# Widening the routed token record from 132 to 144 words, with the padding cleared among the Pool engine's constants

A Trainium2 kernel in raw Bass, reviewed for correctness before it was run.

## The reference

~~~python
import numpy as np
import jax
import jax.numpy as jnp
def _softmax(x, axis=-1):
    return jax.nn.softmax(x, axis=axis)
def _gelu(x):
    return jax.nn.gelu(x, approximate=True)
def _silu(x):
    return jax.nn.silu(x)
def _sigmoid(x):
    return jax.nn.sigmoid(x)
def _layernorm(x, axis=-1, eps=1e-05):
    m = jnp.mean(x, axis=axis, keepdims=True)
    v = jnp.var(x, axis=axis, keepdims=True)
    return (x - m) / jnp.sqrt(v + eps)
def _scatter_add(tgt, idx, src, axis=0):
    return tgt.at[idx].add(src)
def _segment_sum(src, seg, n):
    return jax.ops.segment_sum(src, seg, n)
kernel_name = 'mk_flamingo_gated_d1_seqx_r8_8a0301'
def setup_inputs(seed: int=0):
    np.random.seed(seed)
    _w = jnp.asarray
    def _rec_inputs():
        import jax
        import jax.numpy as jnp
        _rk = jax.random.key(seed)
        x = -0.0002928 + 1 * jax.random.normal(jax.random.fold_in(_rk, 1), (128, 64, 128), jnp.float32)
        _lenS = 64 - jax.random.randint(jax.random.fold_in(_rk, 7), (128,), 0, max(1, 64 // 4) + 1, jnp.int32)
        _lenS2 = 64 - jax.random.randint(jax.random.fold_in(_rk, 8), (128,), 0, max(1, 64 // 4) + 1, jnp.int32)
        _ctx_1024P = jax.random.normal(jax.random.fold_in(_rk, 11), (128, 16, 128), jnp.float32)
        _ctx_1024c = jax.random.dirichlet(jax.random.fold_in(_rk, 511), 0.3 * jnp.ones((16,), jnp.float32), (128, 64))
        _ctx_1024t = jnp.einsum('bsk,bkd->bsd', _ctx_1024c, _ctx_1024P)
        _ctx_1024t = _ctx_1024t * jax.lax.rsqrt(jnp.mean(jnp.square(_ctx_1024t)) + 1e-12) * 0.953939
        ctx_1024 = -1.39393e-06 + 0.999914 * (_ctx_1024t + 0.3 * jax.random.normal(jax.random.fold_in(_rk, 611), (128, 64, 128), jnp.float32))
        _g = jax.random.normal(jax.random.fold_in(_rk, 9001), (2, 1), jnp.float32)
        _g = jnp.sign(_g) * jnp.maximum(jnp.abs(_g), 1.0) + (_g == 0) * 1.0
        g_xattn = _g[0]
        g_ffn = _g[1]
        return (x, ctx_1024, g_xattn, g_ffn)
    x, ctx_1024, g_xattn, g_ffn = _rec_inputs()
    def _L0_xattn_setup():
        import jax, jax.numpy as jnp
        import numpy as np
        D_MODEL = 128
        NUM_HEADS = 16
        D_K = D_MODEL // NUM_HEADS
        def _split_heads(x):
            B, S, _ = x.shape
            return x.reshape(B, S, NUM_HEADS, D_K).transpose(0, 2, 1, 3)
        key = jax.random.key(seed)
        ks = jax.random.split(key, 11)
        B, S = (2, 256)
        scale = 1.0 / np.sqrt(D_MODEL)
        inp = {'q': jax.random.normal(ks[0], (B, S, D_MODEL), jnp.float32), 'k': jax.random.normal(ks[1], (B, S, D_MODEL), jnp.float32), 'v': jax.random.normal(ks[2], (B, S, D_MODEL), jnp.float32), 'W_q': jax.random.normal(ks[3], (D_MODEL, D_MODEL), jnp.float32) * scale, 'b_q': jnp.zeros((D_MODEL,), jnp.float32), 'W_k': jax.random.normal(ks[4], (D_MODEL, D_MODEL), jnp.float32) * scale, 'b_k': jnp.zeros((D_MODEL,), jnp.float32), 'W_v': jax.random.normal(ks[5], (D_MODEL, D_MODEL), jnp.float32) * scale, 'b_v': jnp.zeros((D_MODEL,), jnp.float32), 'W_o': jax.random.normal(ks[6], (D_MODEL, D_MODEL), jnp.float32) * scale, 'b_o': jnp.zeros((D_MODEL,), jnp.float32)}
        return inp
    _L0_xattn_all = _L0_xattn_setup()
    _L0_xattn_in = {k: v for k, v in _L0_xattn_all.items() if k in ('W_q', 'b_q', 'W_k', 'b_k', 'W_v', 'b_v', 'W_o', 'b_o')}
    del _L0_xattn_all
    def _L0_ffn_setup():
        import jax, jax.numpy as jnp
        import numpy as np
        B, T, E, C, H, G = (2, 256, 8, 128, 256, 16)
        key = jax.random.key(seed)
        ks = jax.random.split(key, 7)
        return {'hidden_states': jax.random.normal(ks[0], (B, T, C), jnp.float32), 'w_red': jax.random.normal(ks[1], (C, G), jnp.float32) * 0.02, 'wg': jax.random.normal(ks[2], (E, G), jnp.float32), 'W1': jax.random.normal(ks[3], (E, C, H), jnp.float32) * 0.02, 'b1': jax.random.normal(ks[4], (E, H), jnp.float32) * 0.02, 'W2': jax.random.normal(ks[5], (E, H, C), jnp.float32) * 0.02, 'b2': jax.random.normal(ks[6], (E, C), jnp.float32) * 0.02}
    _L0_ffn_all = _L0_ffn_setup()
    _L0_ffn_in = {k: v for k, v in _L0_ffn_all.items() if k in ('w_red', 'wg', 'W1', 'b1', 'W2', 'b2')}
    del _L0_ffn_all
    return {'x': x, 'ctx_1024': ctx_1024, 'g_xattn': g_xattn, 'g_ffn': g_ffn, 'L0_xattn_W_q': _L0_xattn_in['W_q'], 'L0_xattn_b_q': _L0_xattn_in['b_q'], 'L0_xattn_W_k': _L0_xattn_in['W_k'], 'L0_xattn_b_k': _L0_xattn_in['b_k'], 'L0_xattn_W_v': _L0_xattn_in['W_v'], 'L0_xattn_b_v': _L0_xattn_in['b_v'], 'L0_xattn_W_o': _L0_xattn_in['W_o'], 'L0_xattn_b_o': _L0_xattn_in['b_o'], 'L0_ffn_w_red': _L0_ffn_in['w_red'], 'L0_ffn_wg': _L0_ffn_in['wg'], 'L0_ffn_W1': _L0_ffn_in['W1'], 'L0_ffn_b1': _L0_ffn_in['b1'], 'L0_ffn_W2': _L0_ffn_in['W2'], 'L0_ffn_b2': _L0_ffn_in['b2']}
def reference(x, ctx_1024, g_xattn, g_ffn, L0_xattn_W_q, L0_xattn_b_q, L0_xattn_W_k, L0_xattn_b_k, L0_xattn_W_v, L0_xattn_b_v, L0_xattn_W_o, L0_xattn_b_o, L0_ffn_w_red, L0_ffn_wg, L0_ffn_W1, L0_ffn_b1, L0_ffn_W2, L0_ffn_b2):
    import jax
    import jax.numpy as jnp
    def _L0_xattn_ref(q, k, v, W_q, b_q, W_k, b_k, W_v, b_v, W_o, b_o):
        import jax, jax.numpy as jnp
        import numpy as np
        D_MODEL = 128
        NUM_HEADS = 16
        D_K = D_MODEL // NUM_HEADS
        def _split_heads(x):
            B, S, _ = x.shape
            return x.reshape(B, S, NUM_HEADS, D_K).transpose(0, 2, 1, 3)
        qh = _split_heads(q @ W_q + b_q)
        kh = _split_heads(k @ W_k + b_k)
        vh = _split_heads(v @ W_v + b_v)
        scores = jnp.einsum('bhqd,bhkd->bhqk', qh, kh) / jnp.sqrt(jnp.asarray(D_K, qh.dtype))
        probs = jax.nn.softmax(scores, axis=-1)
        ctx = jnp.einsum('bhqk,bhkd->bhqd', probs, vh)
        B, H, S, Dk = ctx.shape
        out = ctx.transpose(0, 2, 1, 3).reshape(B, S, D_MODEL)
        return out @ W_o + b_o
    def _L0_ffn_ref(hidden_states, w_red, wg, W1, b1, W2, b2):
        import jax, jax.numpy as jnp
        import numpy as np
        B, T, E, C, H, G = (2, 256, 8, 128, 256, 16)
        b, t, c = hidden_states.shape
        x = hidden_states.reshape(-1, c)
        x_red = x @ w_red
        wg_n = wg / jnp.maximum(jnp.linalg.norm(wg, axis=1, keepdims=True), 0.0001)
        logits = x_red @ wg_n.T
        gates = jax.nn.softmax(logits, axis=1)
        scores = jnp.max(gates, axis=1)
        idx = jnp.argmax(gates, axis=1)
        h = jnp.einsum('nc,ech->neh', x, W1) + b1[None]
        h = jnp.take_along_axis(h, idx[:, None, None], axis=1)[:, 0, :]
        h = jax.nn.gelu(h, approximate=False)
        o = jnp.einsum('nh,ehc->nec', h, W2) + b2[None]
        o = jnp.take_along_axis(o, idx[:, None, None], axis=1)[:, 0, :]
        o = o * scores[:, None]
        return o.reshape(b, t, c)
    x = x + jnp.tanh(g_xattn[0]) * _L0_xattn_ref(_layernorm(x, axis=-1), ctx_1024, ctx_1024, L0_xattn_W_q, L0_xattn_b_q, L0_xattn_W_k, L0_xattn_b_k, L0_xattn_W_v, L0_xattn_b_v, L0_xattn_W_o, L0_xattn_b_o)
    x = x + jnp.tanh(g_ffn[0]) * _L0_ffn_ref(_layernorm(x, axis=-1), L0_ffn_w_red, L0_ffn_wg, L0_ffn_W1, L0_ffn_b1, L0_ffn_W2, L0_ffn_b2)
    return x
_drawn_inputs = setup_inputs
def setup_inputs(seed=0):
    import zlib
    import numpy as np
    out = dict(_drawn_inputs(seed))
    spreads = {'L0_xattn_b_q': (0.0, 0.447),
     'L0_xattn_b_k': (0.0, 0.8),
     'L0_xattn_b_v': (0.0, 0.1),
     'L0_xattn_b_o': (0.0, 0.1)}
    factors = {'L0_ffn_w_red': 8.0,
     'L0_ffn_wg': 8.0,
     'L0_ffn_W1': 8.0,
     'L0_ffn_b1': 8.0,
     'L0_ffn_W2': 8.0,
     'L0_ffn_b2': 8.0}
    for name, (base, spread) in spreads.items():
        noise = np.random.default_rng([zlib.crc32(name.encode()), seed]).standard_normal(out[name].shape)
        drawn = base * np.exp(spread * noise) if base else spread * noise
        out[name] = jnp.asarray(drawn.astype(out[name].dtype))
    for name, factor in factors.items():
        out[name] = (out[name] * factor).astype(out[name].dtype)
    return out
~~~

## The kernel before

This version passed the check below.

Parts that the change does not touch are left out, as marked.

~~~python
from contextlib import ExitStack
import concourse.bass as bass
from concourse import mybir
ALU = mybir.AluOpType
ACT = mybir.ActivationFunctionType
F32 = mybir.dt.float32
BF16 = mybir.dt.bfloat16
U32 = mybir.dt.uint32
I32 = mybir.dt.int32
AX_X = mybir.AxisListType.X
P = 128
D = 128
H = 16
DK = D // H
S = 64
B = 128
N = B * S
CU = 4
CT = CU * P
NC = N // CT
NU = N // P
RT = 4
HI = H // RT
EPS = 1e-5
ISC = float(DK) ** -0.5
NE = 8
GD = 16
HID = 256
HH = HID // P
NT = (N + NE * (P - 1)) // P
RW = D + 4
R_RSTD, R_MEAN, R_GATE, R_ID = D, D + 1, D + 2, D + 3
ROWS = N + P
NB = 10
LAG1, LAG2, LAGV, LAGO = 4, 10, 11, 12
GROUPS = [(0, 16), (16, 32), (32, 48), (48, 64)]
T1 = (GROUPS[-1][0] * P - NE * (P - 1)) // P
T2 = NT - T1
SLOTS = NU + LAGO + 2
def x1_slot(c):
    return CU * c + CU - 1 + LAGO
def gate_slots(c):
    first = x1_slot(c) + 1
    if c == NC - 1:
        return first, first, first, first + 1, first + 1
    if c == NC - 2:
        return first, first + 1, first + 2, first + 3, first + 3
    return first, first + 1, first + 2, first + 3, first + 5
def route_slot(g):
    return gate_slots(GROUPS[g][1] // CU - 1)[4] + 1
def count_slot(g):
    r = route_slot(g)
    return r + 3 if r + 3 < CU * NC else r + 1
def gated_block(nc, x, ctx_in, g_xattn, g_ffn, W_q, b_q, W_k, b_k, W_v, b_v, W_o, b_o, w_red, wg, W1, b1, W2, b2, out):
    es = ExitStack()
    with es:
        def sb(name, shape, dt=F32):
            return es.enter_context(nc.sbuf_tensor(name, shape, dt))
        def pb(name, shape, dt=F32):
            return es.enter_context(nc.psum_tensor(name, shape, dt))
        def sem(name):
            return es.enter_context(nc.semaphore(name))
        x_t = x.rearrange("(t two) s d -> (two s) t d", two=2)
        c_t = ctx_in.rearrange("(t two) s d -> (two s) t d", two=2)
        out_rows = out.rearrange("b s d -> (b s) d")
        records = nc.dram_tensor("records", [NE * ROWS + P, RW], F32, kind="Internal").ap()
        b2_parts = nc.dram_tensor("b2_parts", [3, NE * D], BF16, kind="Internal").ap()
        ident = sb("ident", [P, P])
        wq, wk, wv, wo = (sb(n, [P, D]) for n in ("wq", "wk", "wv", "wo"))
        wqp, wkp = sb("wqp", [P, D]), sb("wkp", [P, D])
        brow, browp = sb("brow", [1, 2, D]), sb("browp", [1, 2, D])
        one = sb("one", [1, 1])
        b16 = sb("b16", [P, 2])
        bvc, bvb = sb("bvc", [P, 1]), sb("bvb", [P, D])
        bo, tgbo = sb("bo", [P, D]), sb("tgbo", [P, D])
        gx, tg, gf, tgf = (sb(n, [P, 1]) for n in ("gx", "tg", "gf", "tgf"))
        wo4 = sb("wo4", [P, 2, 2, D])
        swap = sb("swap", [P, P])
        bmask = sb("bmask", [P, 2])
        kz = sb("kz", [P, 48])
        usum = sb("usum", [P, 8])
        usel = sb("usel", [P, CU, S], BF16)
        imask = sb("imask", [P, HI], BF16)
        mhalf = sb("mhalf", [P, CU])
        wred, wredT = sb("wred", [P, GD]), sb("wredT", [GD, P])
        wgs, wgn, wg2 = (sb(n, [NE, GD]) for n in ("wgs", "wgn", "wg2"))
        wgT = sb("wgT", [GD, NE])
        nrm = sb("nrm", [NE, 4])
        wmean = sb("wmean", [GD, 2])
        wc = sb("wc", [P, NE])
        w1 = sb("w1", [P, NE, HID])
        w2 = sb("w2", [P, NE, HH, D])
        w1l = sb("w1l", [P, NE, HID])
        bw = sb("bw", [P, 8])
        bhl = sb("bhl", [P, 3, 8], BF16)
        br = sb("br", [P, 2, 8])
        b2s = sb("b2s", [P, NE, D], BF16)
        pick = sb("pick", [P, P], BF16)
        tri, ones = sb("tri", [P, P], BF16), sb("ones", [P, P], BF16)
        XR = sb("XR", [P, NU, RW])
        X = XR[:, :, 0:D]
        XC = [sb(f"XC{i}", [P, CU, D]) for i in range(2)]
        C = [sb(f"C{i}", [P, CU, D]) for i in range(2)]
        st, mv = sb("st", [P, CU, 6]), sb("mv", [P, CU, 2])
        ve, rstd = sb("ve", [P, CU]), sb("rstd", [P, CU])
        gst, gmv = sb("gst", [P, CU, 6]), sb("gmv", [P, CU, 2])
        gve, grstd = sb("gve", [P, CU]), sb("grstd", [P, CU])
        xn = sb("xn", [P, CU, D])
        xT, cT, xgT = sb("xT", [P, CT]), sb("cT", [P, CT]), sb("xgT", [P, CT])
        Qf = sb("Qf", [P, CT])
        qb = [sb(f"qb{i}", [P, CT], BF16) for i in range(2)]
        kb = sb("kb", [P, CT], BF16)
        kT = [sb(f"kT{i}", [P, CT]) for i in range(3)]
        Kd = [sb(f"Kd{i}", [P, HI, CT], BF16) for i in range(2)]
        Qd = [sb(f"Qd{i}", [P, HI, CT]) for i in range(3)]
        V = [sb(f"V{i}", [P, CU, H, 32]) for i in range(3)]
        mx = [sb(f"mx{i}", [P, RT, P // RT]) for i in range(2)]
        mS = [sb(f"mS{i}", [P, P], BF16) for i in range(2)]
        MD = [sb(f"MD{i}", [P, HI, P], BF16) for i in range(2)]
        PT = [sb(f"PT{i}", [P, H, S]) for i in range(2)]
        rec = sb("rec", [P, P])
        OT = [sb(f"OT{i}", [P, P]) for i in range(2)]
        rank, ebase = sb("rank", [P, NE]), sb("ebase", [P, NE])
        base = [sb(f"base{i}", [P, NE]) for i in range(len(GROUPS))]
        lg = sb("lg", [P, NU, NE])
        oh = sb("oh", [P, NU, NE], BF16)
        pos = sb("pos", [P, NU], U32)
        gn = max(b - a for a, b in GROUPS)
        ex, ey, ky = (sb(n, [P, gn, NE]) for n in ("ex", "ey", "ky"))
        col = sb("col", [P, 6, gn])
        cnt = sb("cnt", [P, gn + 1, NE])
        blank = sb("blank", [P, RW])
        eid, row = sb("eid", [P, NT], I32), sb("row", [P, NT], I32)
        tile_i, tile_no = sb("tile_i", [P, T1], I32), sb("tile_no", [P, T1])
        cmpt = sb("cmpt", [P, T1, NE])
        rowf, rsum = sb("rowf", [P, T1]), sb("rsum", [P, T1])
        tl = sb("tl", [P, 10, NE])
        ti = sb("ti", [P, 2, NE], I32)
        edge = sb("edge", [P, NE + 1])
        bpos = sb("bpos", [P, NE], I32)
        rr = [sb(f"rr{i}", [P, RW]) for i in range(NB)]
        fo = [sb(f"fo{i}", [P, D]) for i in range(NB)]
        fx = [sb(f"fx{i}", [P, D]) for i in range(2)]
        fxT = [sb(f"fxT{i}", [P, P]) for i in range(2)]
        fg = [sb(f"fg{i}", [P, HID]) for i in range(2)]
        fgT = [sb(f"fgT{i}", [P, HH, P]) for i in range(2)]
        sc = pb("sc", [P, RT, 512])
        pv = pb("pv", [P, 512])
        m0, m1, m2 = (pb(n, [P, 512]) for n in ("m0", "m1", "m2"))
        x_in = [sem(f"x_in{i}") for i in range(2)]
        c_in = [sem(f"c_in{i}") for i in range(2)]
        qk_in, w_in = sem("qk_in"), sem("w_in")
        we_in, bp_out, bs_in, w1_in, w1_ok = (sem(n) for n in ("we_in", "bp_out", "bs_in", "w1_in", "w1_ok"))
        ident_ok, const_ok, zero_v, zero_p = sem("ident_ok"), sem("const_ok"), sem("zero_v"), sem("zero_p")
        pstep = sem("pstep")
        kz_ok, perm_ok, brow_ok, bvb_ok, sel_ok = (sem(n) for n in ("kz_ok", "perm_ok", "brow_ok", "bvb_ok", "sel_ok"))
        bcol_ps, b16_ok, tg_ok, bvo_ps, tgbo_ok = (sem(n) for n in ("bcol_ps", "b16_ok", "tg_ok", "bvo_ps", "tgbo_ok"))
        nrm_ok, wgn_ok, wred_ps, wgn_ps, wgT_ok, wc_ps, wc_ok = (
            sem(n) for n in ("nrm_ok", "wgn_ok", "wred_ps", "wgn_ps", "wgT_ok", "wc_ps", "wc_ok"))
        bhl_ok = sem("bhl_ok")
        chain = sem("chain")
        st_ok, mv_ok, ve_ok, rstd_ok, xn_ok, xb_ok = (
            sem(n) for n in ("st_ok", "mv_ok", "ve_ok", "rstd_ok", "xn_ok", "xb_ok"))
        xT_ps, cT_ps, xT_sb, cT_sb = (sem(n) for n in ("xT_ps", "cT_ps", "xT_sb", "cT_sb"))
        q_ps, k_ps, v_ps = (sem(n) for n in ("q_ps", "k_ps", "v_ps"))
        qb_ok, qf_ok, kb_ok, kT_ok, v_ok = (sem(n) for n in ("qb_ok", "qf_ok", "kb_ok", "kT_ok", "v_ok"))
        kd_in = [sem(f"kd_in{i}") for i in range(2)]
        qd_in = [sem(f"qd_in{i}") for i in range(3)]
        md_ok = sem("md_ok")
        imask_ok, swap_ok, swap_ps, wo4_ok = (sem(n) for n in ("imask_ok", "swap_ok", "swap_ps", "wo4_ok"))
        s1_ps, mx_ok, mT_ps, mS_ok, s2_ps, pt_ok = (sem(n) for n in ("s1_ps", "mx_ok", "mT_ps", "mS_ok", "s2_ps", "pt_ok"))
        pv_ps, rec_ok, ot_ok, x1_ok = (sem(n) for n in ("pv_ps", "rec_ok", "ot_ok", "x1_ok"))
        gst_ok, gmv_ok, g_stat, g_rstd, g_pay, g_tr, g_xT, g_lg, g_lgv = (
            sem(n) for n in ("gst_ok", "gmv_ok", "g_stat", "g_rstd", "g_pay", "g_tr", "g_xT", "g_lg", "g_lgv"))
        diff_ok, ex_ok, oh_ok, cnt_ps, cnt_rd, pos_ok, gate_ok = (
            sem(n) for n in ("diff_ok", "ex_ok", "oh_ok", "cnt_ps", "cnt_rd", "pos_ok", "gate_ok"))
        rec_out, fill_out, blank_out = sem("rec_out"), sem("fill_out"), sem("blank_out")
        eid_ok, row_ok, bpos_ok = sem("eid_ok"), sem("row_ok"), sem("bpos_ok")
        r_in = [sem(f"r_in{i}") for i in range(NB)]
        scat = [sem(f"scat{i}") for i in range(NB)]
        f_xn, f_tr, f_xT, f_h, f_g, f_gtr, f_gT, f_o, f_out = (
            sem(n) for n in ("f_xn", "f_tr", "f_xT", "f_h", "f_g", "f_gtr", "f_gT", "f_o", "f_out"))
        NQK, NWI, NWE = 4, 8, 1 + NE
        def pv_turn(k):
            return k - LAGV + 1
        def block_of(t, b):
            return slice(32 * t, 32 * t + 32), slice(S * b, S * b + S)
        def tokens(n, b):
            u = n % CU
            return slice(P * u + S * b, P * u + S * b + S)
        gate_tr, gate_lg, gate_st, gate_mv = {}, {}, {}, {}
        for c in range(NC):
            a, m, t, l0, l1 = gate_slots(c)
            gate_st.setdefault(a, []).append(c)
            gate_mv.setdefault(m, []).append(c)
            gate_tr.setdefault(t, []).append(c)
            gate_lg.setdefault(l0, []).append((c, 0))
            gate_lg.setdefault(l1, []).append((c, 1))
        route_at = {route_slot(g): g for g in range(len(GROUPS))}
        count_at = {count_slot(g): g for g in range(len(GROUPS))}
        sends = {10: (3, 3), 11: (3, 3), 12: (2, 2), 14: (3, 3), 15: (4, 6), 17: (0, 9), 18: (0, 7)}
        def gate_banks(c):
            return {NC - 1: (m0, m1, m0), NC - 2: (m2, m2, m1)}.get(c, (m2, m2, m2))
        f_bank = (pv, m2)
        LAST = len(GROUPS) - 1
        PHASE2 = 3
        SEND0 = 5
        def first_of_four(i):
            return (i if i < T1 else i - T1) % 4 == 0
        def four(i):
            return range(i, min(i + 4, T1 if i < T1 else NT))
        block = es.enter_context(nc.Block())
        @block.sync
        def _(sp):
            def load_x(c):
                sp.dma_start(XC[c % 2][:, :, :], x_t[:, CU * c:CU * c + CU]).then_inc(x_in[c % 2], 16)
            def load_c(c):
                sp.dma_start(C[c % 2][:, :, :], c_t[:, CU * c:CU * c + CU]).then_inc(c_in[c % 2], 16)
            load_x(0)
            load_c(0)
            load_x(1)
            load_c(1)
            def weights(s):
                for e in range(2 * s - 2, 2 * s):
                    if 1 <= s < 5:
                        sp.dma_start(w1[:, e], W1[e]).then_inc(w1_in, 16)
                        sp.dma_start(w1l[:, e], W1[e, D - 1:D, :].to_broadcast([P, HID])).then_inc(w1_in, 16)
                for e in range(2 * s - 10, 2 * s - 8):
                    if 5 <= s < 9:
                        sp.dma_start(w2[:, e], W2.rearrange("e (m p) c -> e p m c", m=HH)[e]).then_inc(we_in, 16)
                if s == 5:
                    sp.wait_ge(bhl_ok, 1)
                    for r in range(3):
                        sp.dma_start(b2_parts[r].rearrange("(p b) -> p b", b=8), bhl[:, r, :]).then_inc(bp_out, 16)
                if s == 7:
                    sp.wait_ge(bp_out, 16 * 3)
                    sp.wait_ge(const_ok, 1)
                    sp.dma_start(b2s[0:3, :, :].rearrange("p e c -> p (e c)"), b2_parts).then_inc(bs_in, 16)
                if s == 9:
                    sp.wait_ge(w1_ok, 2)
                    sp.dma_start(w1[D - 1:D, :, :], b1.rearrange("(o e) h -> o e h", o=1)).then_inc(bs_in, 16)
            for s in range(NC):
                if s + 2 < NC:
                    sp.wait_ge(xn_ok, s + 1)
                    sp.wait_ge(xb_ok, s + 1)
                    load_x(s + 2)
                    sp.wait_ge(cT_ps, s + 1)
                    load_c(s + 2)
                sp.wait_ge(kb_ok, s + 1)
                if s < 2:
                    sp.wait_ge(zero_v, s + 1)
                else:
                    sp.wait_ge(s1_ps, CU * (s - 1))
                for i in range(HI):
                    sp.dma_start(Kd[s % 2][i::HI, i, :], kb[i::HI, :]).then_inc(kd_in[s % 2], 16)
                sp.wait_ge(qf_ok, s + 1)
                if s < 3:
                    sp.wait_ge(zero_v, s + 3)
                else:
                    sp.wait_ge(s2_ps, CU * (s - 2))
                for i in range(HI):
                    sp.dma_start(Qd[s % 3][i::HI, i, :], Qf[i::HI, :]).then_inc(qd_in[s % 3], 16)
                weights(s)
            row_of = {}
            def record(i):
                q = i % NB
                if i >= NB:
                    sp.wait_ge(scat[q], 16 * (i // NB))
                if first_of_four(i):
                    row_of.update(zip(four(i), nc.values_load_multi_w_load_instructions(
                        row[0:1, four(i).start:four(i).stop], (mybir.EngineType.SP,), min_val=0, max_val=NE * ROWS,
                        skip_runtime_bounds_check_because="a count of rows, cut at the blank block's first")[1]))
                sp.dma_start(rr[q][:, :], records[bass.ds(row_of.pop(i), P), :]).then_inc(r_in[q], 16)
            sp.wait_ge(row_ok, 1)
            sp.wait_ge(rec_out, 16 * GROUPS[LAST][0])
            for i in range(T1):
                record(i)
                e = (i - NB) // 2
                if i == NB:
                    sp.wait_ge(bpos_ok, 1)
                if (i - NB) % 2 == 0 and 0 <= e < NE:
                    r = sp.value_load(bpos[0:1, e:e + 1], min_val=0, max_val=NE * ROWS)
                    sp.dma_start(records[bass.ds(r, P), :], blank[:, :]).then_inc(blank_out, 16)
            sp.wait_ge(fill_out, 16)
            sp.wait_ge(blank_out, 16 * NE)
            sp.wait_ge(rec_out, 16 * NU)
            sp.wait_ge(row_ok, 2)
            for i in range(T1, NT):
                record(i)
            for q in range(NB):
                sp.wait_ge(scat[q], 16 * ((NT - 1 - q) // NB + 1))
        @block.gpsimd
        def _(pool):
            nc.gpsimd.memset(one[:, :], 1.0)
            nc.gpsimd.memset(mhalf[:, :], -0.5)
            nc.gpsimd.memset(ident[:, :], 0.0).then_inc(pstep, 1)
            pool.wait_ge(pstep, 1)
            nc.gpsimd.affine_select(out=ident[:, :], in_=ident[:, :], compare_op=ALU.not_equal, fill=1.0, base=0,
                                    pattern=[[-1, P]], channel_multiplier=1).then_inc(ident_ok, 1)
            def norm(c):
                pool.wait_ge(ve_ok, c + 1)
                nc.gpsimd.tensor_tensor(rstd[:, :], ve[:, :], mhalf[:, :], ALU.pow).then_inc(rstd_ok, 1)
                pool.wait_ge(rstd_ok, c + 1)
                if c >= 1:
                    pool.wait_ge(xT_ps, c)
                for u in range(CU):
                    i = nc.gpsimd.tensor_scalar(xn[:, u, :], XC[c % 2][:, u, :], mv[:, u, 0:1], rstd[:, u:u + 1],
                                                ALU.subtract, ALU.mult)
                i.then_inc(xn_ok, 1)
                if c == 0:
                    pool.wait_ge(tgbo_ok, 1)
                nc.gpsimd.tensor_tensor(X[:, CU * c:CU * c + CU, :], XC[c % 2][:, :, :],
                                        tgbo[:, :].rearrange("p (o d) -> p o d", o=1).to_broadcast([P, CU, D]),
                                        ALU.add).then_inc(xb_ok, 1)
            def gate_norm(c):
                pool.wait_ge(g_stat, c + 1)
                nc.gpsimd.tensor_tensor(grstd[:, :], gve[:, :], mhalf[:, :], ALU.pow).then_inc(g_rstd, 1)
                pool.wait_ge(g_rstd, c + 1)
                nc.gpsimd.tensor_copy(XR[:, CU * c:CU * c + CU, R_MEAN], gmv[:, :, 0])
                nc.gpsimd.tensor_copy(XR[:, CU * c:CU * c + CU, R_RSTD], grstd[:, :]).then_inc(g_pay, 1)
            def fold_bias(half):
                pool.wait_ge(w1_in, 16 * 2 * NE)
                r = slice(NE // 2 * half, NE // 2 * half + NE // 2)
                nc.gpsimd.tensor_tensor(w1[:, r, :], w1[:, r, :], w1l[:, r, :], ALU.subtract).then_inc(w1_ok, 1)
            def send(first, last):
                for u in range(first, last):
                    for g in range(len(GROUPS)):
                        if u == GROUPS[g][0]:
                            pool.wait_ge(pos_ok, g + 1)
                            pool.wait_ge(gate_ok, g + 1)
                    nc.gpsimd.indirect_dma_start(out=records, out_offset=bass.IndirectOffsetOnAxis(ap=pos[:, u:u + 1], axis=0),
                                                 in_=XR[:, u, :], in_offset=None).then_inc(rec_out, 16)
            nc.gpsimd.memset(V[0][:, :, :, :], 0.0).then_inc(zero_p, 1)
            norm(0)
            pool.wait_ge(nrm_ok, 1)
            nc.gpsimd.tensor_tensor(nrm[:, 1:2], nrm[:, 0:1], nrm[:, 3:4], ALU.pow).then_inc(nrm_ok, 1)
            nc.gpsimd.memset(V[1][:, :, :, :], 0.0).then_inc(zero_p, 1)
            nc.gpsimd.memset(V[2][:, :, :, :], 0.0).then_inc(zero_p, 1)
            def constants():
                nc.gpsimd.memset(tri[:, :], 1.0)
                nc.gpsimd.memset(ones[:, :], 1.0)
                nc.gpsimd.memset(blank[:, :], 0.0)
                nc.gpsimd.memset(b2s[:, :, :].bitcast(U32), 0)
                nc.gpsimd.memset(pick[:, :].bitcast(U32), 0)
                for e in range(NE):
                    nc.gpsimd.memset(rank[:, e:e + 1], float(NE - e))
                    nc.gpsimd.memset(ebase[:, e:e + 1], float(ROWS * e))
                nc.gpsimd.iota(tile_i[:, :], pattern=[[1, T1]], base=0, channel_multiplier=0)
                nc.gpsimd.iota(pos[:, :].bitcast(I32), pattern=[[P, NU]], base=0, channel_multiplier=1).then_inc(pstep, 1)
                pool.wait_ge(pstep, 2)
                nc.gpsimd.affine_select(out=tri[:, :], in_=tri[:, :], compare_op=ALU.is_gt, fill=0.0, base=0,
                                        pattern=[[1, P]], channel_multiplier=-1)
                nc.gpsimd.memset(pick[0:3, :], 1.0)
                nc.gpsimd.tensor_copy(tile_no[:, :], tile_i[:, :])
                nc.gpsimd.tensor_copy(XR[:, :, R_ID].bitcast(I32), pos[:, :].bitcast(I32))
                nc.gpsimd.memset(blank[:, R_ID:R_ID + 1].bitcast(I32), N).then_inc(const_ok, 1)
                pool.wait_ge(const_ok, 1)
                pool.dma_start(records[NE * ROWS:NE * ROWS + P, :], blank[:, :]).then_inc(fill_out, 16)
            def spread(c):
                pool.wait_ge(mS_ok, c + 1)
                if c == 0:
                    pool.wait_ge(imask_ok, 1)
                if c >= 2:
                    pool.wait_ge(s2_ps, CU * (c - 1))
                nc.gpsimd.tensor_tensor(MD[c % 2][:, :, :],
                                        mS[c % 2][:, :].rearrange("p (o t) -> p o t", o=1).to_broadcast([P, HI, P]),
                                        imask[:, :].rearrange("p (i o) -> p i o", o=1).to_broadcast([P, HI, P]),
                                        ALU.mult).then_inc(md_ok, 1)
            sent = 0
            for s in range(NC + 4):
                if 2 <= s < NC + 2:
                    spread(s - 2)
                before, behind = sends.get(s, (0, 0))
                if before:
                    send(sent, sent + before)
                if s + 1 < NC:
                    norm(s + 1)
                if s == 1:
                    constants()
                if s >= 4:
                    gate_norm(s - 4)
                if 6 <= s < 8:
                    fold_bias(s - 6)
                send(sent + before, sent + before + behind)
                sent += before + behind
            for i in range(NT):
                q = i % NB
                pool.wait_ge(f_out, i + 1)
                nc.gpsimd.indirect_dma_start(
                    out=out_rows, out_offset=bass.IndirectOffsetOnAxis(ap=rr[q][:, R_ID:R_ID + 1].bitcast(U32), axis=0),
                    in_=fo[q][:, :], in_offset=None, bounds_check=N - 1, oob_is_err=False).then_inc(scat[q], 16)
                u = GROUPS[LAST][0] + i - SEND0
                if GROUPS[LAST][0] <= u < NU:
                    send(u, u + 1)
        @block.scalar
        def _(act):
            act.dma_start(wk[:, :], W_k).then_inc(qk_in, 16)
            act.dma_start(wq[:, :], W_q).then_inc(qk_in, 16)
            for i, b_ in enumerate((b_q, b_k)):
                act.dma_start(brow[:, i, :], b_.rearrange("(o n) -> o n", o=1)).then_inc(qk_in, 16)
            act.dma_start(wv[:, :], W_v).then_inc(w_in, 16)
            act.dma_start(wo[:, :], W_o).then_inc(w_in, 16)
            act.dma_start(gx[:, :], g_xattn.rearrange("(o n) -> o n", o=1).to_broadcast([P, 1])).then_inc(w_in, 16)
            act.dma_start(gf[:, :], g_ffn.rearrange("(o n) -> o n", o=1).to_broadcast([P, 1])).then_inc(w_in, 16)
            act.dma_start(bvc[:, :], b_v.rearrange("(n o) -> n o", o=1)).then_inc(w_in, 16)
            act.dma_start(bo[:, :], b_o.rearrange("(o n) -> o n", o=1).to_broadcast([P, D])).then_inc(w_in, 16)
            act.dma_start(wred[:, :], w_red).then_inc(w_in, 16)
            act.dma_start(wgs[:, :], wg).then_inc(w_in, 16)
            act.dma_start(bw[:, :], b2.rearrange("e (a b) -> (e a) b", b=8)).then_inc(we_in, 16)
            act.wait_ge(w_in, 16 * NWI)
            nc.scalar.activation(tg[:, :], gx[:, :], ACT.Tanh)
            nc.scalar.activation(tgf[:, :], gf[:, :], ACT.Tanh).then_inc(tg_ok, 1)
            act.wait_ge(bcol_ps, 1)
            nc.scalar.mul(b16[:, 0:1], m2[:, 0:1], ISC)
            nc.scalar.activation(b16[:, 1:2], m2[:, 1:2], ACT.Copy).then_inc(b16_ok, 1)
            act.wait_ge(b16_ok, 1)
            for k in range(SLOTS):
                s, j = k // CU, k % CU
                n = k - LAG2
                if 0 <= n < NU:
                    act.wait_ge(s2_ps, n + 1)
                    act.wait_ge(mx_ok, min(k - LAG1 + 1, NU))
                    if n >= 2:
                        act.wait_ge(pv_ps, pv_turn(n - 2 + LAGV))
                    nc.scalar.activation(PT[n % 2][:, :, :].rearrange("p (t i) q -> p t (i q)", t=RT), sc[:, :, 256:512],
                                         ACT.Exp).then_inc(pt_ok, 1)
                if j == 0 and s < NC:
                    act.wait_ge(xT_ps, s + 1)
                    if s >= 1:
                        act.wait_ge(q_ps, s)
                    nc.scalar.activation(xT[:, :], m0[:, :], ACT.Copy).then_inc(xT_sb, 1)
                    act.wait_ge(cT_ps, s + 1)
                    if s >= 1:
                        act.wait_ge(v_ps, s)
                    nc.scalar.activation(cT[:, :], m1[:, :], ACT.Copy).then_inc(cT_sb, 1)
                if j == 1 and s < NC:
                    act.wait_ge(k_ps, s + 1)
                    if s >= 1:
                        act.wait_ge(kd_in[(s - 1) % 2], 16 * HI * ((s - 1) // 2 + 1))
                    nc.scalar.activation(kb[:, :], m1[:, :], ACT.Identity, bias=b16[:, 1:2]).then_inc(kb_ok, 1)
                    if s >= 3:
                        act.wait_ge(s2_ps, CU * (s - 2))
                    nc.scalar.activation(kT[s % 3][:, :], m1[:, :], ACT.Identity, bias=b16[:, 1:2]).then_inc(kT_ok, 1)
                if j == 2 and s < NC:
                    act.wait_ge(q_ps, s + 1)
                    if s >= 2:
                        act.wait_ge(s1_ps, CU * (s - 1))
                    nc.scalar.activation(qb[s % 2][:, :], m0[:, :], ACT.Identity, bias=b16[:, 0:1], scale=ISC).then_inc(qb_ok, 1)
                    if s >= 1:
                        act.wait_ge(qd_in[(s - 1) % 3], 16 * HI * ((s - 1) // 3 + 1))
                    nc.scalar.activation(Qf[:, :], m0[:, :], ACT.Identity, bias=b16[:, 0:1], scale=ISC).then_inc(qf_ok, 1)
                for c in gate_tr.get(k, ()):
                    act.wait_ge(g_tr, c + 1)
                    if c >= 1:
                        act.wait_ge(g_lg, 2 * c)
                    nc.scalar.activation(xgT[:, :], gate_banks(c)[0][:, :], ACT.Copy).then_inc(g_xT, 1)
                if j == 3 and s < NC:
                    act.wait_ge(v_ps, s + 1)
                    if s < 3:
                        act.wait_ge(zero_p, s + 1)
                    else:
                        act.wait_ge(pv_ps, pv_turn(CU * (s - 3) + CU - 1 + LAGV))
                    for b in range(2):
                        r = slice(S * b, S * b + S)
                        i = nc.scalar.activation(V[s % 3][r, :, :, DK * b:DK * b + DK].rearrange("p u h d -> p (u h) d"),
                                                 m1[r, :].rearrange("p (a d) -> p a d", d=DK), ACT.Copy)
                    i.then_inc(v_ok, 1)
                if j == 0 and 2 <= s < NC + 2:
                    act.wait_ge(mT_ps, s - 1)
                    if s >= 4:
                        act.wait_ge(md_ok, s - 3)
                    nc.scalar.activation(mS[s % 2][:, :], m2[:, 0:P], ACT.Copy, scale=-1.0).then_inc(mS_ok, 1)
                for c, half in gate_lg.get(k, ()):
                    act.wait_ge(g_lg, 2 * c + half + 1)
                    u = CU * c + 2 * half
                    nc.scalar.activation(lg[:, u:u + 2, :].rearrange("p u e -> p (u e)"), gate_banks(c)[1 + half][:, 16 * half:16 * half + 16],
                                         ACT.Copy).then_inc(g_lgv, 1)
                if k - 1 in route_at:
                    g = route_at[k - 1]
                    m = GROUPS[g][1] - GROUPS[g][0]
                    act.wait_ge(diff_ok, g + 1)
                    nc.scalar.activation(ey[:, 0:m, :], ex[:, 0:m, :], ACT.Exp).then_inc(ex_ok, 1)
            def last_gate():
                m = GROUPS[LAST][1] - GROUPS[LAST][0]
                act.wait_ge(diff_ok, LAST + 1)
                nc.scalar.activation(ey[:, 0:m, :], ex[:, 0:m, :], ACT.Exp).then_inc(ex_ok, 1)
            for k in range(NT + 1):
                if k == 1:
                    last_gate()
                if k < NT:
                    act.wait_ge(f_tr, k + 1)
                    if k >= 2:
                        act.wait_ge(f_h, k - 1)
                    nc.scalar.activation(fxT[k % 2][:, :], sc[:, k % 2, 0:P], ACT.Copy).then_inc(f_xT, 1)
                if k >= 1:
                    i = k - 1
                    act.wait_ge(f_h, i + 1)
                    if i >= 2:
                        act.wait_ge(f_gtr, i - 1)
                    nc.scalar.activation(fg[i % 2][:, :], sc[:, 2 + i % 2, 0:HID], ACT.Gelu).then_inc(f_g, 1)
        @block.vector
        def _(dve):
            vc = [0]
            def link(i):
                vc[0] += 1
                i.then_inc(chain, 1)
                dve.wait_ge(chain, vc[0])
            link(nc.vector.memset(kz[:, :], 0.0))
            nc.vector.memset(kz[0:S, 16:16 + DK], 1.0)
            nc.vector.memset(kz[S:P, 16 + DK:32], 1.0).then_inc(kz_ok, 1)
            for i in range(2):
                nc.vector.memset(Kd[i][:, :, :].bitcast(U32), 0).then_inc(zero_v, 1)
            nc.vector.memset(mx[0][:, :, :], 0.0)
            nc.vector.memset(mx[1][:, :, :], 0.0)
            nc.vector.memset(nrm[:, 3:4], 0.5)
            for i in range(2):
                nc.vector.memset(fx[i][:, D - 1:D], 1.0)
            dve.wait_ge(qk_in, 16 * NQK)
            for w, wp in ((wk, wkp), (wq, wqp)):
                nc.vector.tensor_copy(wp[:, :].rearrange("p (t d i) -> p t d i", t=RT, d=DK),
                                      w[:, :].rearrange("p (t i d) -> p t d i", t=RT, d=DK)).then_inc(perm_ok, 1)
            for i in range(2):
                b = nc.vector.tensor_copy(browp[:, i, :].rearrange("o (t d i) -> o t d i", t=RT, d=DK),
                                          brow[:, i, :].rearrange("o (t i d) -> o t d i", t=RT, d=DK))
            b.then_inc(brow_ok, 1)
            def stat(c):
                dve.wait_ge(x_in[c % 2], 16 * (c // 2 + 1))
                for u in range(CU):
                    i = nc.vector.bn_stats(st[:, u, :], XC[c % 2][:, u, :])
                i.then_inc(st_ok, 1)
            def stat_sum(c):
                dve.wait_ge(st_ok, c + 1)
                if c >= 1:
                    dve.wait_ge(xn_ok, c)
                for u in range(CU):
                    i = nc.vector.bn_aggr(mv[:, u, :], st[:, u, :])
                i.then_inc(mv_ok, 1)
                dve.wait_ge(mv_ok, c + 1)
                nc.vector.tensor_scalar_add(ve[:, :], mv[:, :, 1], EPS).then_inc(ve_ok, 1)
            stat(0)
            stat_sum(0)
            dve.wait_ge(w_in, 16 * NWI)
            nc.vector.tensor_copy(bvb[:, :], bvc[:, 0:1].to_broadcast([P, D])).then_inc(bvb_ok, 1)
# ... lines 544 to 615 left out
            def route_peak(g):
# ... lines 617 to 620 left out
                dve.wait_ge(g_pay, l // CU)
                link(nc.vector.tensor_tensor(e_, lg[:, f:l, :], XR[:, f:l, R_RSTD:R_RSTD + 1].to_broadcast([P, m, NE]), ALU.mult))
                link(nc.vector.tensor_reduce(c_[:, 0], e_, AX_X, ALU.max))
                nc.vector.tensor_tensor(e_, e_, wide(c_[:, 0], m), ALU.subtract).then_inc(diff_ok, 1)
# ... lines 625 to 648 left out
            def route_gate(g):
# ... lines 650 to 654 left out
                link(nc.vector.reciprocal(c_[:, 4], c_[:, 3]))
                nc.vector.tensor_scalar(XR[:, f:l, R_GATE], c_[:, 4], tgf[:, 0:1], None, ALU.mult).then_inc(gate_ok, 1)
            def running(a, b):
                w = 1
# ... lines 659 to 1074 left out
_INS = ["x", "ctx_1024", "g_xattn", "g_ffn", "L0_xattn_W_q", "L0_xattn_b_q", "L0_xattn_W_k", "L0_xattn_b_k",
        "L0_xattn_W_v", "L0_xattn_b_v", "L0_xattn_W_o", "L0_xattn_b_o", "L0_ffn_w_red", "L0_ffn_wg",
        "L0_ffn_W1", "L0_ffn_b1", "L0_ffn_W2", "L0_ffn_b2"]
def kernel(**inputs):
# ... lines 1079 to 1084 left out
    for name in _INS:
        a = _np.ascontiguousarray(inputs[name])
        arrays[f"in_{name}"] = a
        args.append(nc.dram_tensor(f"in_{name}", a.shape, _mybir.dt.from_np(a.dtype), kind="ExternalInput").ap())
    args.append(nc.dram_tensor("out_0", (B, S, D), F32, kind="ExternalOutput").ap())
# ... lines 1090 to 1093 left out
~~~

## The change

Each token travels to its expert's region in DRAM as one record: 128 features, then the rstd, mean, gate and token id. The change pads that record from 528 to 576 bytes, so that rows in `records`, `XR`, `blank` and the `rr` buffers have a pitch that is a multiple of 64 bytes. The twelve new words of every `XR` record are zeroed once, in `constants()` on the Pool engine. The scatter can then still send a whole record from one contiguous run.

~~~diff
--- before.py
+++ after.py
@@ -27,9 +27,9 @@
 GD = 16
 HID = 256
 HH = HID // P
 NT = (N + NE * (P - 1)) // P
-RW = D + 4
+RW = D + 16
 R_RSTD, R_MEAN, R_GATE, R_ID = D, D + 1, D + 2, D + 3
 ROWS = N + P
 NB = 10
 LAG1, LAG2, LAGV, LAGO = 4, 10, 11, 12
@@ -339,8 +339,9 @@
             def constants():
                 nc.gpsimd.memset(tri[:, :], 1.0)
                 nc.gpsimd.memset(ones[:, :], 1.0)
                 nc.gpsimd.memset(blank[:, :], 0.0)
+                nc.gpsimd.memset(XR[:, :, R_ID + 1:RW], 0.0)
                 nc.gpsimd.memset(b2s[:, :, :].bitcast(U32), 0)
                 nc.gpsimd.memset(pick[:, :].bitcast(U32), 0)
                 for e in range(NE):
                     nc.gpsimd.memset(rank[:, e:e + 1], float(NE - e))
~~~

## The check

The check is the build for the chip, then a run in the instruction-level simulator with its race detector on. The run must end, and the outputs must be finite and agree with the reference within bounds. The ways it can end:

A. it passes
B. a data race: two accesses to the same memory (SBUF, PSUM or DRAM) that nothing orders, a PSUM bank conflict among them
C. a semaphore race: a wait that different increments can meet, or an increment or clear that is not ordered with a wait and can change what the wait sees
D. deadlock or hang: instructions wait on each other for ever, whether the build finds the cycle, the simulator stops, or the run times out
E. NaN or inf turns up in an output or on the way
F. wrong values: finite, but they differ from the reference by more than the check allows
G. a read of memory that was never written or still holds another tile's data, or an access out of bounds
H. the build refuses the kernel: no space, an operand or instruction that the hardware rules do not allow, or a check of the builder such as low-precision accumulation
I. the chip stops the program with an error

## The review, before the run

**SBUF space.** `RW` sizes three on-chip buffers.
- `XR` holds 64 records per partition and grows from 33,792 to 36,864 bytes.
- The ten `rr` tiles grow from 5,280 to 5,760 bytes in total.
- `blank` grows from 528 to 576 bytes.

The increase is 3,600 bytes per partition. Adding up every `sb(...)` line gives about 200,900 bytes after the change. The largest items are `XR`, `Qd` and `V` at 24,576 each, and `w1`, `w2`, `w1l`, `Kd` and `PT` at 8,192 each. The Trainium skill's SBUF page gives about 208 KiB usable on trn2, which is 212,992 bytes. About 12 KB is left, enough for rounding up the small tensors. The earlier version, at about 197,300 bytes, was already over 192 KiB and built, so the limit is not the trn1 figure.

**Uninitialised bytes.** `send` reads `in_=XR[:, u, :]`, so the new columns 132 to 143 now leave SBUF. The added `memset(XR[:, :, R_ID + 1:RW], 0.0)` covers exactly those columns for all 64 values of `u`. Columns 128 to 131 keep their writers: `gate_norm`, `route_gate` and the `R_ID` copy. `blank` is cleared over its full width by `memset(blank[:, :], 0.0)`, so filler rows are complete too. Every record row that is written is written whole, by a send or by a blank block. Row coverage of `records` is unchanged, so `rr` loads meet no newly unwritten words.

**Order of the new memset against its readers.** The memset precedes the `iota` that increments `pstep`, and Pool then executes `pool.wait_ge(pstep, 2)` and later `pool.wait_ge(const_ok, 1)`. The existing clear of `blank` sits at the same place and is consumed by a Pool DMA under the same two waits. `constants()` runs at `s == 1`. The first `send` is at `s = 10` on the same queue, so every scatter follows those waits.

**Order against other writers of `XR`.** The new columns have no other writer.
- `norm` writes columns 0 to 127 through `X`.
- `R_ID` is column 131, one below the slice.
- DVE's gate goes to column 130.

The existing strided copy into `XR[:, :, R_ID]` spans the same set of records in the same function. A span-wise view of strided accesses would therefore have met similar pairs before. `gate_norm` also writes `R_MEAN` and `R_RSTD` back to back with interleaved spans.

**Semaphores.** The memset carries no increment, so `pstep` and `const_ok` keep their counts: 1 then 2 on `pstep`, and 1 on `const_ok`. The cost is 768 elements per partition of Pool time at one step. No wait depends on elapsed time, and no new cycle appears.

**DRAM indexing.** `records` is declared with `RW`. The shown indirect scatters and the `records[bass.ds(...), :]` accesses index whole rows, so the pitch follows the shape. `NE * ROWS` is 66,560, and a 128-row read from there ends at 66,688, exactly the row count. The tensor is about 38 MB, and byte offsets fit 32 bits easily. `blank`, `rr` and `XR[:, u, :]` all have width 144, so DMA shapes match.

**Layout and dtype.** `X = XR[:, :, 0:D]` now steps 144 words per record, which every access pattern takes from the tensor. The bitcasts of `R_ID` stay 4-byte aligned. The memset is a three-dimensional pattern in SBUF, within partition rows, and touches no PSUM.

**Numerics.** Apart from `send`, the shown readers of `rr` and `XR` pick fields by `R_*` names or `0:D`. Padding is carried, not computed on.

**Least trusted place.** The omitted DVE and TensorE code could hold a literal 132 or a flattened view of a record. The shown code always uses names. The SBUF total is second, and its margin closes it.

A 93%, B 2%, C 0.5%, D 0.5%, E 0.5%, F 1%, G 0.5%, H 1.5%, I 0.5%

Forecast: A

## The result

The version passed the check. It also gave the right result on a Trainium2 chip.

## An earlier try

An earlier version of this change read memory that it had not written, or went out of bounds:

~~~text
RuntimeError: Attempt to read data for sbuf tensor XR (id: 52) accessed memory that's partially uninitialized
~~~

From that version to this one:

~~~diff
--- before.py
+++ after.py
@@ -334,18 +334,19 @@
             norm(0)
             pool.wait_ge(nrm_ok, 1)
             nc.gpsimd.tensor_tensor(nrm[:, 1:2], nrm[:, 0:1], nrm[:, 3:4], ALU.pow).then_inc(nrm_ok, 1)
             nc.gpsimd.memset(V[1][:, :, :, :], 0.0).then_inc(zero_p, 1)
             nc.gpsimd.memset(V[2][:, :, :, :], 0.0).then_inc(zero_p, 1)
             def constants():
                 nc.gpsimd.memset(tri[:, :], 1.0)
                 nc.gpsimd.memset(ones[:, :], 1.0)
                 nc.gpsimd.memset(blank[:, :], 0.0)
+                nc.gpsimd.memset(XR[:, :, R_ID + 1:RW], 0.0)
                 nc.gpsimd.memset(b2s[:, :, :].bitcast(U32), 0)
                 nc.gpsimd.memset(pick[:, :].bitcast(U32), 0)
                 for e in range(NE):
                     nc.gpsimd.memset(rank[:, e:e + 1], float(NE - e))
                     nc.gpsimd.memset(ebase[:, e:e + 1], float(ROWS * e))
                 nc.gpsimd.iota(tile_i[:, :], pattern=[[1, T1]], base=0, channel_multiplier=0)
                 nc.gpsimd.iota(pos[:, :].bitcast(I32), pattern=[[P, NU]], base=0, channel_multiplier=1).then_inc(pstep, 1)
                 pool.wait_ge(pstep, 2)
                 nc.gpsimd.affine_select(out=tri[:, :], in_=tri[:, :], compare_op=ALU.is_gt, fill=0.0, base=0,
~~~

## Which parts matter

Each of these was run through the same check:

- the change without its part at lines 31 to 31 (from `RW = D + 4`) of the kernel before: was refused by the build ("AssertionError: Memset output 0 (XR) has a count below 1 in its access pattern [[8448, 128], [132, 64], [1, 0]] ([step, count] per dimension): it is an empty slice. Skip the instruction when the slice is empty (on trn2 a count of 0 can hang the engine's next instruction) /   line 1091, in kernel: gated_block(nc, *args) /   line 292, in gated_block: @block.gpsimd")
- the change without its part at lines 343 to 343 (from `nc.gpsimd.memset(b2s[:, :, :].bitcast(U32), 0)`) of the kernel before: read memory that it had not written, or went out of bounds ("RuntimeError: Attempt to read data for sbuf tensor XR (id: 52) accessed memory that's partially uninitialized")

## Why

The change makes each record twelve words wider and zeroes those words in `XR` before any record leaves. The two halves depend on each other, and the runs show both directions.

**Unwritten padding.** `send` ships a whole record: `in_=XR[:, u, :]`. With `RW = D + 16` that covers columns 0 to 143.
- Named writers cover columns 0 to 131: `norm` through `X`, then `R_RSTD`, `R_MEAN`, `R_GATE` and `R_ID`.
- Columns 132 to 143 have one shown writer, `nc.gpsimd.memset(XR[:, :, R_ID + 1:RW], 0.0)`.

The earlier try had the wider `RW` without that line and stopped with "accessed memory that's partially uninitialized", naming `XR`. The run with the memset left out, which is the same code, gave the same error. The message does not name the reading instruction. The indirect DMA in `send` is the only full-width read of `XR` in the shown code, so it is the likely one.

**The other direction.** With the old `RW = D + 4`, `R_ID + 1` equals `RW` and the slice is empty. The build refused that version: "has a count below 1 in its access pattern [[8448, 128], [132, 64], [1, 0]]".

**Memset before send.** `constants()` runs at `s == 1`, and the first key of `sends` is 10. Both are on the Pool queue. After the memset comes the `iota` with `.then_inc(pstep, 1)`, then `pool.wait_ge(pstep, 2)`. The last memset of `constants()` raises `const_ok`, and Pool waits for that too before any DMA of `send`. A memset placed after the first send could have let that send read unwritten bytes (not run).

**Overlap with live fields.** The slice starts one column past `R_ID`, so it shares no byte with the features or the four named fields. A lower bound of `R_ID + 2` would have left column 132 unwritten (not run). An upper bound short of `RW` would have left the tail unwritten (not run).

**Filler records.** `blank` is declared `[P, RW]` and cleared whole by `memset(blank[:, :], 0.0)`, so it widened without an edit. A clear written as `0:D + 4` would have sent unwritten columns to `records` (not run).

**Shapes and space.** `records`, `XR`, `blank` and `rr` all take their width from `RW`, so both sides of every shown DMA stay equal. `records` has 66,688 rows, and a 128-row read from row 66,560 ends exactly there. The `sb(...)` lines add up to about 200,900 bytes per partition, against the roughly 208 KiB that the Trainium skill's SBUF page gives as usable on trn2.

**Semaphores.** The memset carries no increment, so `pstep` and `const_ok` keep their counts.

**Not settled.** The omitted lines may read records too. The pass shows that they agree with the new width, not how they index. No run shows whether the wider pitch saves time.

## On a chip

The version also gave the right result on a Trainium2 chip, so for correctness in that run little is left open. Nothing shown measures time there, and nothing shown tells what the earlier try without the memset would have done on a chip. That the new memset has finished before a scatter reads it rests in the code on the `pstep` and `const_ok` waits.

## The review in hindsight

The forecast of A was right. The deciding step was the one on uninitialised bytes: it saw that `in_=XR[:, u, :]` carries the new columns and that the memset "covers exactly those columns for all 64 values of `u`". The earlier try and the run without the memset, which are the same code, both failed on unwritten bytes of `XR`, by the error raised.

The step on order also holds: `constants()` at `s == 1`, first send at `s = 10`, same queue, with the `pstep` and `const_ok` waits between.

The SBUF total was worked out from the `sb(...)` lines and fits the successful build. The review named the omitted DVE and TensorE code as its least trusted place, a fair limit that the pass removed. It did not mention that the memset slice is empty at the old width, but that could not affect this version.

## What to carry to other kernels

When a buffer row is widened, list every instruction that reads the whole row and find, for each new column, a writer that is ordered before that read; here one missing memset was enough for a read of unwritten memory. Buffers cleared with `[:, :]` follow the new width by themselves, while rows filled field by field do not. A slice whose bounds come from two constants should be checked at the old and the new values: with the old `RW`, the padding slice was empty and the build refused it.
